# A change to a kernel

A Trainium2 kernel in Tile. Each change is traced through the code before it is run; then its result is given, and at the end why.

## The inputs

From the reference program:

~~~python
kernel_name = 'mk_hybrid_d2_jaxref_r8_b82ba6'
~~~

The reference program's inputs, by name, type and shape:

~~~text
L0_attn_a_x: float32 [4, 512, 256]
L0_attn_a_wq: float32 [256, 3072]
L0_attn_a_wkv_a: float32 [256, 128]
L0_attn_a_kv_norm_w: float32 [64]
L0_attn_a_wkv_b: float32 [64, 4096]
L0_attn_a_wo: float32 [2048, 256]
L0_attn_b_g_norm: float32 [256]
L0_attn_b_Wq: float32 [256, 2048]
L0_attn_b_Wkv: float32 [256, 256]
L0_attn_b_Wout: float32 [2048, 256]
L0_attn_b_g_out: float32 [256]
L0_ffn_weight: float32 [256, 256]
L0_ffn_scale: float32 [256]
L1_attn_a_Wq: float32 [256, 128]
L1_attn_a_Wk: float32 [256, 128]
L1_attn_a_Wv: float32 [256, 256]
L1_attn_a_Wg: float32 [256, 256]
L1_attn_a_Wgk1: float32 [256, 16]
L1_attn_a_Wgk2: float32 [16, 128]
L1_attn_a_bgk2: float32 [128]
L1_attn_a_norm_w: float32 [16]
L1_attn_a_Wo: float32 [256, 256]
L1_attn_b_lora_start_indices: int32 [4]
L1_attn_b_Wq: float32 [256, 256]
L1_attn_b_Aq: float32 [4, 16, 256]
L1_attn_b_Bq: float32 [4, 256, 16]
L1_attn_b_Wk: float32 [256, 256]
L1_attn_b_Ak: float32 [4, 16, 256]
L1_attn_b_Bk: float32 [4, 256, 16]
L1_attn_b_Wv: float32 [256, 256]
L1_attn_b_Av: float32 [4, 16, 256]
L1_attn_b_Bv: float32 [4, 256, 16]
L1_attn_b_Wo: float32 [256, 256]
L1_attn_b_Ao: float32 [4, 16, 256]
L1_attn_b_Bo: float32 [4, 256, 16]
L1_ffn_workspace: float32 [16, 256]
L1_ffn_compete_w: float32 [16, 256]
L1_ffn_compete_b: float32 [16]
L1_ffn_write_w: float32 [256, 256]
L1_ffn_write_b: float32 [256]
L1_ffn_in_proj_w: float32 [768, 256]
L1_ffn_in_proj_b: float32 [768]
L1_ffn_out_proj_w: float32 [256, 256]
L1_ffn_out_proj_b: float32 [256]
L1_ffn_ig_w: float32 [1, 256]
L1_ffn_ig_b: float32 [1]
L1_ffn_norm_pre_w: float32 [256]
L1_ffn_norm_post_w: float32 [256]
~~~

## The kernel

This version passes the check below. Parts that the changes do not touch are left out, as marked.

~~~python
from contextlib import ExitStack, contextmanager
import numpy as np
import concourse.bass as bass
import concourse.tile as tile
from concourse import mybir
from concourse.masks import make_causal_mask, make_identity
F32 = mybir.dt.float32
I32 = mybir.dt.int32
U32 = mybir.dt.uint32
AF = mybir.ActivationFunctionType
ALU = mybir.AluOpType
AX = mybir.AxisListType
P = 128
B = 4
T = 512
D = 256
NI = T // P
NC = D // P
H = 16
class Model:
    def __init__(self, ctx, tc, a):
        self.ctx, self.tc, self.nc, self.a = ctx, tc, tc.nc, a
        nc = self.nc
        self.cp = ctx.enter_context(tc.tile_pool(name="const", bufs=1))
        self.pp, self.banks = None, {}
        self.small = ctx.enter_context(tc.tile_pool(name="small", bufs=4))
# ... lines 27 to 38 left out
        self.mask = self.cp.tile([P, P], F32, name="mask", tag="mask")
        make_causal_mask(nc, self.mask, mask_val=-1e30)
        self.ffn_w = self.load(self.cp, "ffn_w")
        self.ffn_s = self.load_row(self.cp, "ffn_s", P)
    def load(self, pool, name):
        ap = self.a[name]
        rows, cols = ap.shape
# ... lines 46 to 70 left out
    def ps(self, tag):
        tag = tag if tag in self.banks else "mm"
        return self.pp.tile([P, 512], F32, name=f"ps_{tag}", tag=tag, bufs=self.banks[tag])
    def evac(self, out, in_, scale=None):
# ... lines 75 to 89 left out
        nc.scalar.activation(out, out, AF.Exp, scale=-0.5)
# ... lines 91 to 127 left out
    def mm(self, out, pairs):
        n = len(pairs)
        for k, (l, r) in enumerate(pairs):
            self.nc.tensor.matmul(out, lhsT=l, rhs=r, start=k == 0, stop=k == n - 1)
    def two(self):
        return self.pp.tile([P, 2, T], F32, name="ps_two", tag="two", bufs=self.banks["two"])
    SWAP = [(m + 16) % 32 for m in range(32)]
    def mla(self):
        nc, tc = self.nc, self.tc
        scale = (128 + 64) ** -0.5
        R = 64
        NG = H // 2
        with tc.tile_pool(name="mla_w", bufs=1) as wp, tc.tile_pool(name="mla_2", bufs=2) as p2, self.psum(
            "ps_mla", two=3, acc=2
        ):
# ... lines 143 to 154 left out
            def fold_queries(c):
                pw = self.two()
                for h in range(H):
                    self.mm(
# ... lines 159 to 162 left out
            def fold_out(g0):
                pw = self.two()
                for m in range(2):
                    for k in range(2):
                        h = 2 * (g0 + m) + k
                        self.mm(pw[k * R : (k + 1) * R, m, :D], [(wvb[:, h, :], wo[:, h, :])])
                nc.vector.tensor_scalar_mul(wy[:, g0 : g0 + 2, :], pw[:, :, :D], nw)
            def rope(dst, pa, mul):
# ... lines 171 to 176 left out
                nc.gpsimd.tensor_tensor(dst, t1, t3, op=ALU.add)
            class Seq:
                pass
            seqs = [Seq() for _ in range(B)]
            qs = {}
            def prepare(b, part):
                s = seqs[b]
                if part == 0:
                    xn = self.norm.tile([P, NI, D], F32, name="xn", tag="xn")
                    s.xt = self.norm.tile([P, NC, T], F32, name="xt", tag="xt")
                    self.layernorm(xn, self.x[b])
                    pt = self.two()
                    for c in range(NC):
                        for i in range(NI):
                            nc.tensor.transpose(
                                pt[:, c, i * P : (i + 1) * P], xn[:, i, c * P : (c + 1) * P], self.ident
                            )
                    nc.scalar.copy(s.xt, pt)
                elif part == 1:
                    pk = self.ps("acc")
                    for i in range(NI):
                        self.mm(
                            pk[:, i * R : (i + 1) * R],
                            [(s.xt[:, c, i * P : (i + 1) * P], wkv[:, c, :]) for c in range(NC)],
                        )
                    s.kv = p2.tile([P, NI, 2, R], F32, name="kv", tag="kv")
                    nc.vector.tensor_copy(s.kv[:, :, 0, :], pk[:, : NI * R].rearrange("p (i r) -> p i r", r=R))
                    sq = p2.tile([P, NI, R], F32, name="kvsq", tag="kvsq")
                    nc.vector.tensor_tensor(sq, s.kv[:, :, 0, :], s.kv[:, :, 0, :], op=ALU.mult)
                    rs = self.small.tile([P, NI], F32, name="kvrs", tag="kvrs")
                    nc.vector.tensor_reduce(rs, sq, axis=AX.X, op=ALU.add)
                    self.rpow(rs, rs, 1.0 / R, 1e-6, self.tmps())
                    for i in range(NI):
                        nc.vector.tensor_scalar_mul(s.kv[:, i, 0, :], s.kv[:, i, 0, :], rs[:, i : i + 1])
                    nc.gpsimd.tensor_copy(s.kv[:, :, 1, :], s.kv[:, :, 0, :])
                elif part == 2:
                    pa = self.ps("acc")
                    self.mm(pa, [(kpa[:, c, :], s.xt[:, c, :]) for c in range(NC)])
                    s.kpe = p2.tile([P, T], F32, name="kpe", tag="kpe")
                    rope(s.kpe, pa, scale)
                elif part == 3:
                    pt = self.ps("acc")
                    for i in range(NI):
                        nc.tensor.transpose(
                            pt[:, i * P : (i + 1) * P], s.kv[:, i, :, :].rearrange("p k r -> p (k r)"), self.ident
                        )
                    s.kvt = p2.tile([P, T], F32, name="kvt", tag="kvt")
                    nc.vector.tensor_scalar(s.kvt, pt, nw, scale, op0=ALU.mult, op1=ALU.mult)
            def queries(b, g):
                cols = slice(g * P, (g + 1) * P)
                xt = seqs[b].xt
                pq = self.two()
                self.mm(pq[:, 1, :], [(wqa[:, c, cols], xt[:, c, :]) for c in range(NC)])
                self.mm(pq[:, 0, :], [(wx[:, c, cols], xt[:, c, :]) for c in range(NC)])
# ... lines 231 to 235 left out
            def scores(b, g, i):
                s = seqs[b]
                qx, qy = qs[b, g]
                n = (i + 1) * P
                rows = slice(i * P, n)
                sc = self.two()
                for q, key, first in ((qx, s.kvt, True), (qy, s.kpe, False)):
                    for k in range(2):
                        r = slice(k * R, (k + 1) * R)
                        nc.tensor.matmul(sc[:, k, :n], lhsT=q[r, rows], rhs=key[r, :n], start=first, stop=not first)
                nc.vector.tensor_tensor(
                    sc[:, :, rows], sc[:, :, rows], self.mask.unsqueeze(1).to_broadcast([P, 2, P]), op=ALU.add
                )
                nm = self.small.tile([P, 2], F32, name="nmax", tag="nmax")
                nc.vector.tensor_reduce(nm, sc[:, :, :n], axis=AX.X, op=ALU.max, negate=True)
                pr = p2.tile([P, 2, T], F32, name="prob", tag="prob", bufs=4)
                sm = self.small.tile([P, 2], F32, name="psum_row", tag="psum_row")
                for k in range(2):
                    nc.scalar.activation(
                        pr[:, k, :n], sc[:, k, :n], AF.Exp, bias=nm[:, k : k + 1], accum_out=sm[:, k : k + 1]
                    )
                nc.vector.reciprocal(sm, sm)
                nc.gpsimd.tensor_tensor(
                    pr[:, :, :n], pr[:, :, :n], sm.unsqueeze(2).to_broadcast([P, 2, n]), op=ALU.mult
# ... lines 260 to 262 left out
            def turn(b, g, i, pr):
# ... lines 264 to 266 left out
                pt = self.two()
                for k in range(2):
                    for j in range(i + 1):
                        keys = slice(j * P, (j + 1) * P)
                        nc.tensor.transpose(pt[:, k, keys], pr[:, k, keys], self.ident)
# ... lines 272 to 274 left out
            def values(b, g):
                s, prt = seqs[b], prts.pop((b, g))
                if g == 0:
                    s.ot = p2.tile([P, NG, T], F32, name="ot", tag="ot", bufs=1)
                po = self.ps("acc")
                for j in range(NI):
                    for k in range(2):
                        nc.tensor.matmul(
                            po[k * R : (k + 1) * R, j * P :], lhsT=s.kv[:, j, 0, :], rhs=prt[:, k, j, j * P :],
                            start=j == 0, stop=j == NI - 1,
                        )
                self.evac(s.ot[:, g, :], po)
            def output(b, i):
                py = self.ps("acc")
                ot = seqs[b].ot
                self.mm(py[:, :D], [(ot[:, g, i * P : (i + 1) * P], wy[:, g, :]) for g in range(NG)])
                nc.vector.tensor_tensor(self.x[b][:, i, :], self.x[b][:, i, :], py[:, :D], op=ALU.add)
            self.logs()
            with tc.manual_schedule(engines={mybir.EngineType.PE}):
                for c in range(NC):
                    fold_queries(c)
                for part in range(4):
                    prepare(0, part)
# ... lines 298 to 301 left out
                for n in range(len(steps) + LAG + 4):
                    if n < len(steps):
# ... lines 304 to 311 left out
                        if b + 1 < B and i in (1, 3) and g in (4, 5):
                            prepare(b + 1, (g - 4) * 2 + (i == 3))
# ... lines 314 to 316 left out
                    if 0 <= m < len(steps) and steps[m][2] == NI - 1:
                        values(*steps[m][:2])
                    for late in range(2):
                        m = n - LAG - 2 - late
                        if 0 <= m < len(steps) and steps[m][1:] == (NG - 1, NI - 1):
                            output(steps[m][0], 2 * late)
                            output(steps[m][0], 2 * late + 1)
    def ffn(self):
# ... lines 325 to 327 left out
        with tc.tile_pool(name="ffn", bufs=2) as p2:
            for b in range(B):
# ... lines 330 to 332 left out
                for i in range(NI):
                    py = self.ps("mm")
                    self.mm(py[:, :D], [(xt[:, c, i * P : (i + 1) * P], w[:, c, :]) for c in range(NC)])
# ... lines 336 to 355 left out
                for i in range(NI):
                    nc.vector.scalar_tensor_tensor(
                        self.x[b][:, i, :], y[:, i, :], f[:, i : i + 1], self.x[b][:, i, :],
                        op0=ALU.mult, op1=ALU.add,
# ... lines 360 to 369 left out
    def cos(self, w):
# ... lines 371 to 373 left out
        with tc.tile_pool(name="cos_2", bufs=2) as p2, self.psum("ps_cos", two=3, acc=2):
            def normed(b):
# ... lines 376 to 379 left out
                pt = self.two()
# ... lines 381 to 385 left out
            def keys(xt):
                pkv = self.two()
                for j in range(NI):
                    self.mm(
# ... lines 390 to 397 left out
                sq = p2.tile([P, NI, P], F32, name="cksq", tag="cksq", bufs=1)
                nc.vector.tensor_tensor(sq, k, k, op=ALU.mult)
                rk = self.small.tile([P, NI], F32, name="crk", tag="crk")
                nc.vector.tensor_reduce(rk, sq, axis=AX.X, op=ALU.add)
# ... lines 402 to 405 left out
            def turn(k):
                pt = self.ps("acc")
# ... lines 408 to 417 left out
            def project(t, pair):
                if pair == 0:
# ... lines 420 to 422 left out
                pq = self.two()
                for k in range(2):
                    h = t.h0 + pair * 2 + k
                    self.mm(pq[:, k, :], [(wq[:, c, h * P : (h + 1) * P], xt[:, c, :]) for c in range(NC)])
                sq = t.sq[pair] = p2.tile([P, 2, T], F32, name="csq", tag="csq")
                nc.scalar.activation(sq, pq, AF.Square)
                nc.vector.tensor_copy(t.q[:, pair * 2 : pair * 2 + 2, :], pq)
            def rows(parts):
                pr = self.ps("acc")
                for k, part in enumerate(parts):
                    nc.tensor.matmul(pr[k * 32 : (k + 1) * 32, :], lhsT=self.ones[:, :32], rhs=part, start=True, stop=True)
                return pr
            def spread_rows(r, dst):
                for pair in range(2):
                    pb = self.two()
                    for k in range(2):
                        g = slice((pair * 2 + k) * 32, (pair * 2 + k + 1) * 32)
                        nc.tensor.matmul(pb[:, k, :], lhsT=spread[g, :], rhs=r[g, :], start=True, stop=True)
                    part = dst[:, pair * 2 : pair * 2 + 2, :]
                    nc.vector.tensor_tensor(part, part, pb, op=ALU.mult)
            def query_norms(t):
                pr = rows([t.sq[k // 2][:, k % 2, :] for k in range(4)])
                t.rn = p2.tile([P, T], F32, name="crn", tag="crn")
                self.rpow(
                    t.rn, pr, 1.0 / 16, 1e-12 / 4096,
                    [p2.tile([P, T], F32, name=f"crp{k}", tag=f"crp{k}", bufs=1) for k in range(2)],
                )
            def scores(t, k, pair):
                if k == 0 and pair == 0:
                    t.es = p2.tile([P, 4, T], F32, name="es", tag="es")
                    t.o = p2.tile([P, 4, T], F32, name="cot", tag="cot", bufs=5)
                if pair == 0:
                    t.e = p2.tile([P, NI, T], F32, name="e", tag="e")
                kt = seq[t.b]["kt"]
                sc = self.two()
                for n in range(2):
                    j = pair * 2 + n
                    self.mm(sc[:, n, :], [(kt[:, j * P : (j + 1) * P], t.q[:, k, :])])
                nc.scalar.activation(t.e[:, pair * 2 : pair * 2 + 2, :], sc, AF.Exp)
            def values(t, k):
                po = self.ps("acc")
                v = seq[t.b]["v"]
                self.mm(po, [(v[:, j, :], t.e[:, j, :]) for j in range(NI)])
                nc.vector.tensor_copy(t.o[:, k, :], po)
                e2 = p2.tile([P, 2, T], F32, name="e2", tag="e2")
                nc.gpsimd.tensor_tensor(e2, t.e[:, 0:2, :], t.e[:, 2:4, :], op=ALU.add)
                nc.vector.tensor_tensor(t.es[:, k, :], e2[:, 0, :], e2[:, 1, :], op=ALU.add)
            def sums(t):
                pr = rows([t.es[:, k, :] for k in range(4)])
                t.rd = p2.tile([P, T], F32, name="crd", tag="crd", bufs=1)
                nc.vector.reciprocal(t.rd, pr)
            def output(ts):
                b = ts[0].b
                y = p2.tile([P, NI, D], F32, name="cy", tag="cy", bufs=1)
                for i in range(NI):
                    py = self.ps("acc")
                    self.mm(
                        py[:, :D],
                        [(t.o[:, k, i * P : (i + 1) * P], wo[:, t.h0 + k, :]) for t in ts for k in range(4)],
                    )
                    nc.scalar.copy(y[:, i, :], py[:, :D])
                self.layernorm(y, y)
                nc.gpsimd.tensor_tensor(y, y, w["go"].unsqueeze(1).to_broadcast([P, NI, D]), op=ALU.mult)
                nc.gpsimd.tensor_tensor(self.x[b], self.x[b], y, op=ALU.add)
            def enter(b):
                s = seq[b] = {"xt": normed(b)}
                s["k"], s["v"] = keys(s["xt"])
            self.logs()
            with tc.manual_schedule(engines={mybir.EngineType.PE}):
# ... lines 492 to 497 left out
                for n, t in enumerate(bs + [None]):
                    nxt = bs[n + 1] if n + 1 < len(bs) else None
                    prev = bs[n - 1] if n else None
                    for k in range(4):
# ... lines 502 to 504 left out
                        if nxt and k < 2:
                            if k == 0 and n % NB == NB - 2:
                                enter(nxt.b + 1) if nxt.b + 1 < B else None
                            project(nxt, k)
                            if k == 1 and nxt.h0 == 0:
                                seq[nxt.b]["kt"] = turn(seq[nxt.b]["k"])
                        if prev and k == 1:
                            sums(prev)
                        if nxt and k == 2:
                            query_norms(nxt)
                        if prev and k == 2:
                            spread_rows(prev.rd, prev.o)
                        if nxt and k == 3:
                            spread_rows(nxt.rn, nxt.q)
                        if t:
                            values(t, k)
                        if prev and k == 3 and n % NB == 0:
                            output(bs[n - NB : n])
    def gla_load(self, wp):
# ... lines 524 to 529 left out
        for c in range(NC):
            pz = self.ps("mm")
            self.mm(pz[:, :P], [(g1[:, c * P : (c + 1) * P], w["g2"])])
            self.evac(w["wz"][:, c, :], pz[:, :P])
        return w
    def gla(self, w):
# ... lines 536 to 540 left out
        with tc.tile_pool(name="gla_2", bufs=2) as p2:
            class Seq:
                pass
            seqs = [Seq() for _ in range(B)]
            def proj(out, w, xt, cols=slice(0, P)):
                self.mm(out, [(w[:, c, cols], xt[:, c, :]) for c in range(NC)])
            def prepare(b, part):
                s = seqs[b]
                if part == 0:
                    xn = self.norm.tile([P, NI, D], F32, name="xn", tag="xn")
                    s.xt = self.norm.tile([P, NC, T], F32, name="xt", tag="xt")
                    self.layernorm(xn, self.x[b])
                    pt = self.two()
                    for c in range(NC):
                        for i in range(NI):
                            nc.tensor.transpose(
                                pt[:, c, i * P : (i + 1) * P], xn[:, i, c * P : (c + 1) * P], self.ident
                            )
                    nc.scalar.copy(s.xt, pt)
                elif part == 1:
                    pz = self.ps("mm")
                    proj(pz, wz, s.xt)
                    z = p2.tile([P, T], F32, name="gz", tag="gz")
                    nc.vector.tensor_scalar_add(z, pz, bg)
                    az = p2.tile([P, T], F32, name="gaz", tag="gaz")
                    nc.scalar.activation(az, z, AF.Abs)
                    nc.scalar.activation(az, az, AF.Exp, scale=-1.0)
                    nc.scalar.activation(az, az, AF.Ln, bias=1.0)
                    nc.vector.scalar_tensor_tensor(z, z, 0.0, az, op0=ALU.min, op1=ALU.subtract)
                    s.dec = p2.tile([P, T], F32, name="gdec", tag="gdec")
                    nc.scalar.activation(s.dec, z, AF.Exp, scale=1.0 / 16)
                elif part == 2:
                    pv = self.two()
                    for c in range(NC):
                        proj(pv[:, c, :], wv, s.xt, slice(c * P, (c + 1) * P))
                    s.v = p2.tile([P, NC, T], F32, name="gv", tag="gv")
                    nc.scalar.copy(s.v, pv)
                elif part == 3:
                    pq = self.two()
                    proj(pq[:, 0, :], wq, s.xt)
                    proj(pq[:, 1, :], wk, s.xt)
                    s.qk = p2.tile([P, 2, T], F32, name="gqk", tag="gqk")
                    nc.scalar.copy(s.qk, pq)
            def gate(b):
                s = seqs[b]
                pg = self.two()
                for c in range(NC):
                    proj(pg[:, c, :], wg, s.xt, slice(c * P, (c + 1) * P))
# ... lines 589 to 592 left out
            def states(b, n):
                s = seqs[b]
                c, odd = n // 2, n % 2
                q = s.qk[:, 0, :].unsqueeze(1).to_broadcast([P, 2, T])
                k = s.qk[:, 1, :].unsqueeze(1).to_broadcast([P, 2, T])
                pvs = [self.two() for _ in range(2)]
                for r in range(4):
                    g = slice(r * 32, (r + 1) * 32)
# ... lines 601 to 604 left out
                for pv in pvs:
                    kv = p2.tile([P, 2, T], F32, name="gkv", tag="gkv")
                    nc.vector.tensor_tensor(kv, pv, k, op=ALU.mult)
                    st = p2.tile([P, 2, T], F32, name="gs", tag="gs", bufs=3)
                    for m in range(2):
                        nc.vector.tensor_tensor_scan(
                            st[:, m, :], s.dec, kv[:, m, :], 0.0, op0=ALU.mult, op1=ALU.add
                        )
                    sq = p2.tile([P, 2, T], F32, name="gqs", tag="gqs", bufs=4)
                    nc.gpsimd.tensor_tensor(sq, st, q, op=ALU.mult)
                    qs.append(sq)
                return qs
            def reads(b, n, qs):
                s = seqs[b]
                c, odd = n // 2, n % 2
                if odd == 0:
                    s.po = s.po if c else []
                    s.po.append(self.ps("acc"))
                for r in range(4):
                    nc.tensor.matmul(
                        s.po[c][r * 32 : (r + 1) * 32, :], lhsT=summ[:, odd, :], rhs=qs[r // 2][:, r % 2, :],
                        start=odd == 0, stop=odd == 1,
                    )
                if odd:
# ... lines 629 to 631 left out
                    nc.scalar.activation(s.sq[:, c, :], s.po[c], AF.Square)
                    nc.scalar.activation(s.o[:, c, :], s.po[c], AF.Copy)
            def output(b, part):
                s = seqs[b]
                if part == 0:
                    pr = self.ps("mm")
                    self.mm(pr, [(w["heads"], s.sq[:, c, :]) for c in range(NC)])
                    s.rs = p2.tile([P, T], F32, name="grs", tag="grs", bufs=1)
                    a, t = [p2.tile([P, T], F32, name=f"grp{k}", tag=f"grp{k}", bufs=1) for k in range(2)]
                    nc.vector.tensor_scalar(a, pr, 1.0 / DV, 1e-5, op0=ALU.mult, op1=ALU.add)
                    nc.scalar.activation(s.rs, a, AF.Ln)
                    nc.scalar.activation(s.rs, s.rs, AF.Exp, scale=-0.5)
                    nc.gpsimd.tensor_tensor(t, a, s.rs, op=ALU.mult)
                    nc.gpsimd.tensor_tensor(t, t, s.rs, op=ALU.mult)
                    nc.gpsimd.tensor_scalar(t, t, -0.5, 1.5, op0=ALU.mult, op1=ALU.add)
                    nc.gpsimd.tensor_tensor(s.rs, s.rs, t, op=ALU.mult)
                    for c in range(NC):
                        nc.vector.scalar_tensor_tensor(
                            s.o[:, c, :], s.o[:, c, :], nw[:, c : c + 1], s.rs, op0=ALU.mult, op1=ALU.mult
                        )
                    nc.gpsimd.tensor_tensor(s.o, s.o, s.g, op=ALU.mult)
                else:
                    self.project_add(b, s.o, wo, tag="mm")
            self.logs()
            with tc.manual_schedule(engines={mybir.EngineType.PE}):
                for part in range(4):
                    prepare(0, part)
                held = None
                for n in range(B * NB + 3):
                    b, m = n // NB, n % NB
                    if b < B:
# ... lines 663 to 665 left out
                        if b + 1 < B and m == 2:
                            for part in range(4):
                                prepare(b + 1, part)
                    if b and m == 1:
                        output(b - 1, 0)
                    if b and m == 2:
                        output(b - 1, 1)
# ... lines 673 to 675 left out
    def project_add(self, b, ot, wo, tag="acc"):
        for i in range(NI):
            py = self.ps(tag)
            cols = slice(i * P, (i + 1) * P)
            self.mm(py[:, :D], [(ot[:, c, cols], wo[:, c, :]) for c in range(NC)])
            self.nc.vector.tensor_tensor(self.x[b][:, i, :], self.x[b][:, i, :], py[:, :D], op=ALU.add)
    def ws_load(self, pool):
# ... lines 683 to 689 left out
        nc.vector.tensor_tensor(w["slots"], w["slots"], w["wb"], op=ALU.add)
        nc.vector.tensor_scalar_mul(w["ob"], w["ob"], 0.25)
        w["iota"] = pool.tile([P, T], F32, name="ws_iota", tag="ws_iota")
        nc.gpsimd.iota(
            w["iota"], pattern=[[1, T]], base=0, channel_multiplier=0, allow_small_or_imprecise_dtypes=True
        )
        w["at"] = []
        for k in range(2):
            t = pool.tile([P, NI, 4, 32], F32, name=f"ws_at{k}", tag=f"ws_at{k}")
            nc.gpsimd.memset(t, 0.0)
            w["at"].append(t)
        return w
    def ws_group(self, w, bs, p1, p2):
# ... lines 703 to 710 left out
        for k, b in enumerate(bs):
            self.layernorm(xf[k], self.x[b])
        slots = w["slots"]
        yield
        for rnd in range(2):
            sq = []
            for k in range(nb):
                pt = self.two()
# ... lines 719 to 726 left out
                sq.append(s)
            yield
            pl, pn = self.ps("acc"), self.ps("acc")
            for po, lhs, rhs in ((pn, None, sq), (pl, w["cw"], xt)):
                for c in range(NC):
                    for k in range(nb):
                        nc.tensor.matmul(
                            po[k * 32 : (k + 1) * 32, :], lhsT=self.ones[:, :32] if lhs is None else lhs[:, c, :],
# ... lines 735 to 744 left out
            idf, wt, nm, sm = tile([R, 8], "idf"), tile([R, 4], "wt"), tile([R, 1], "nm"), tile([R, 1], "sm")
            nc.vector.tensor_scalar_mul(nm, top[:, 0:1], -1.0)
            nc.scalar.activation(wt, top[:, 0:4], AF.Exp, bias=nm, accum_out=sm)
# ... lines 748 to 750 left out
            sel = [p2.tile([R, T], F32, name=f"ws_sel{k}", tag=f"ws_sel{k}", bufs=1) for k in range(4)]
            for k in range(4):
# ... lines 753 to 755 left out
                if k == 1:
                    nc.gpsimd.tensor_tensor(sel[0], sel[0], sel[1], op=ALU.add)
            nc.vector.tensor_tensor(sel[2], sel[2], sel[3], op=ALU.add)
            nc.vector.tensor_tensor(sel[0], sel[0], sel[2], op=ALU.add)
            yield
            pt = self.ps("acc")
# ... lines 762 to 767 left out
            yield
            pg = self.ps("acc")
# ... lines 770 to 777 left out
            def turned(src, name):
                pt = self.ps("acc")
# ... lines 780 to 784 left out
            yield
            gt = turned(got, "gt")
            yield
            pw = self.ps("acc")
            self.mm(pw[:R, :D], [(gt[:, c, :], w["ww"][:, c, :]) for c in range(NC)])
            new = tile([R, D], f"new{rnd}")
            nc.vector.tensor_tensor(new, pw[:R, :D], slots[:R], op=ALU.add)
# ... lines 792 to 796 left out
            yield
            st = turned(new, "st")
            if rnd == 0:
                slots = tile([R, D], "slotb")
                nc.gpsimd.tensor_tensor(slots, new, w["wb"][:R], op=ALU.add)
            yield
            pk = self.ps("acc")
            for n, wn in enumerate(("wk", "wv")):
                for e in range(NC):
                    at = (n * NC + e) * R
                    self.mm(
                        pk[:, at : at + R], [(w[wn][:, c, e * P : (e + 1) * P], st[:, c, :]) for c in range(NC)]
                    )
            kv = tile([P, 2 * NC, R], "kv")
            nc.vector.tensor_tensor(
                kv, pk[:, : 4 * R].rearrange("p (n s) -> p n s", s=R),
                w["bkv"].unsqueeze(2).to_broadcast([P, 2 * NC, R]), op=ALU.add,
            )
            yield
            pf, pb = self.two(), self.two()
            for h in range(4):
                m, e = h % 2, h // 2
                r = slice(m * 64, m * 64 + 64)
                for c in range(NC):
                    at = (e * NC + c) * R
                    nc.tensor.matmul(
                        pf[:, m, at : at + R], lhsT=w["wq"][r, e, c * P : (c + 1) * P], rhs=kv[r, e, :],
# ... lines 824 to 833 left out
            yield
            pv = self.two()
            for k in range(nb):
                for h in range(4):
                    m, e = h % 2, h // 2
                    r, at = slice(m * 64, m * 64 + 64), (m * 2 + e) * 32
                    nc.tensor.matmul(
                        pv[at : at + 32, k // 2, k % 2 * D : (k % 2 + 1) * D],
# ... lines 842 to 844 left out
            nc.vector.tensor_tensor(
                vo, pv.rearrange("p a (k d) -> p (a k) d", d=D)[:, :nb, :],
                w["ob"].unsqueeze(1).to_broadcast([P, nb, D]), op=ALU.add,
            )
            yield
            ats = []
            for k in range(nb):
                ps = self.ps("acc")
                for i in range(NI):
                    cols = slice(i * P, (i + 1) * P)
                    self.mm(
                        ps[:, cols].rearrange("p (m e s) -> p m e s", m=2, e=2),
# ... lines 857 to 859 left out
                s3 = ps.rearrange("p (g s) -> p g s", s=32)[:, :, :S]
                mx = p2.tile([P, NI * 4], F32, name="ws_mx", tag="ws_mx")
                nc.vector.tensor_reduce(mx, s3, axis=AX.X, op=ALU.max)
                full = w["at"][k % 2].rearrange("p i h s -> p (i h) s")
                at = full[:, :, :S]
                nc.vector.tensor_tensor(at, s3, mx.unsqueeze(2).to_broadcast([P, NI * 4, S]), op=ALU.subtract)
                nc.scalar.activation(at, at, AF.Exp, scale=1.0 / 8)
                nc.vector.tensor_reduce(mx, at, axis=AX.X, op=ALU.add)
                nc.vector.reciprocal(mx, mx)
                nc.gpsimd.tensor_tensor(at, at, mx.unsqueeze(2).to_broadcast([P, NI * 4, S]), op=ALU.mult)
                ats.append(w["at"][k % 2])
                yield
            atts = []
            for k in range(nb):
                pt = self.ps("acc")
# ... lines 875 to 880 left out
                atts.append(att)
                yield
            for k in range(nb):
                py = self.two().rearrange("p a (i d) -> p (a i) d", d=D)
                for i in range(NI):
                    self.mm(py[:, i, :], [(atts[k][:, i * P : (i + 1) * P], vo[:, k, :])])
                nc.vector.tensor_tensor(xf[k], xf[k], py, op=ALU.add)
# ... lines 888 to 895 left out
                if rnd == 1:
                    nc.gpsimd.tensor_tensor(self.x[bs[k]], self.x[bs[k]], xf[k], op=ALU.add)
                yield
    def ws(self, w):
        nc, tc = self.nc, self.tc
        with tc.tile_pool(name="ws_1", bufs=1) as p1, tc.tile_pool(name="ws_2", bufs=2) as p2:
# ... lines 902 to 905 left out
    def merge(gens, late):
        n, left = 0, dict(enumerate(gens))
        while left:
            for k in list(left):
                if n >= k * late and next(left[k], left) is left:
                    del left[k]
            n += 1
    ONE = 16
    def lora_load(self, wp):
        nc = self.nc
        st = wp.tile([P, 4], I32, name="lo_st", tag="lo_st")
        nc.sync.dma_start(out=st, in_=self.a["lo_starts"].partition_broadcast(P))
        w = {n: self.load(wp, f"lo_{n}") for n in ("aqk", "bqk", "wqk", "avo", "bvo", "wvo", "lidx")}
        w["cos"], w["sin"] = self.load(wp, "rope16_c"), self.load(wp, "rope16_s")
        stf = wp.tile([P, 4], F32, name="lo_stf", tag="lo_stf")
        nc.vector.tensor_copy(stf, st)
        cnt = wp.tile([P, B], F32, name="lo_cnt", tag="lo_cnt")
        for b in range(B):
            le = wp.tile([P, 4], F32, name=f"lo_le{b}", tag=f"lo_le{b}")
            nc.vector.tensor_scalar(le, stf, float(b), None, op0=ALU.is_le)
            nc.vector.tensor_reduce(cnt[:, b : b + 1], le, axis=AX.X, op=ALU.add)
        nc.vector.tensor_scalar(cnt, cnt, 1.0, 0.0, op0=ALU.subtract, op1=ALU.max)
        w["lm"] = lm = wp.tile([P, B], F32, name="lo_lm", tag="lo_lm")
        nc.vector.tensor_scalar(lm, cnt, 3.0, w["lidx"], op0=ALU.min, op1=ALU.is_equal)
        return w
# ... lines 931 to 937 stand in the diff
                for _ in self.lora_steps(w, range(B), p1, p2):
                    pass
    def lora_steps(self, w, order, p1, p2):
        nc, ONE = self.nc, self.ONE
        DK, G = 16, H // 4
        lm, cos, sin = w["lm"], w["cos"], w["sin"]
        wide, vv, nmt = [], [], []
        for s in range(2):
            t = p1.tile([P, 2, H, 32], F32, name=f"lo_wide{s}", tag=f"lo_wide{s}")
            nc.gpsimd.memset(t, 0.0)
            nc.gpsimd.memset(t[:, 1, :, ONE : ONE + 1], 1.0)
            wide.append(t)
            t = p1.tile([P, NI, H, 32], F32, name=f"lo_v{s}", tag=f"lo_v{s}")
            nc.gpsimd.memset(t, 0.0)
            nc.gpsimd.memset(t[:, :, :, ONE : ONE + 1], 1.0)
            vv.append(t)
            t = p1.tile([P, NI, P], F32, name=f"lo_nm{s}", tag=f"lo_nm{s}")
            nc.gpsimd.memset(t, 0.0)
            nmt.append(t)
        class Seq:
            pass
# ... lines 959 to 965 stand in the diff
            am = p2.tile([P, D], F32, name=f"lo_am{n}", tag=f"lo_am{n}")
            nc.vector.tensor_scalar_mul(am, w[f"a{n}"], lm[:, s.b : s.b + 1])
            pw = self.two()
            for c in range(NC):
                self.mm(pw[:, c, :], [(am[:, c * P : (c + 1) * P], w[f"b{n}"])])
            wb = p2.tile([P, NC, 512], F32, name=f"lo_w{n}b", tag=f"lo_w{n}b")
            nc.vector.tensor_tensor(wb, w[f"w{n}"], pw, op=ALU.add)
            return wb
        def norm(s):
            xn = self.norm.tile([P, NI, D], F32, name="xn", tag="xn")
            s.xt = self.norm.tile([P, NC, T], F32, name="xt", tag="xt")
            self.layernorm(xn, self.x[s.b])
            pt = self.two()
            for c in range(NC):
# ... lines 980 to 982 left out
            s.qk = p2.tile([P, 2, G, T], F32, name="lo_t", tag="lo_t")
        def project(s, i):
            cols = slice(i * P, (i + 1) * P)
            pq = self.two()
            self.mm(pq[:, 0, :], [(s.xt[:, c, cols], s.wqk[:, c, :]) for c in range(NC)])
            self.mm(pq[:, 1, :D], [(s.xt[:, c, cols], s.wvo[:, c, :D]) for c in range(NC)])
            pr = pq[:, 0, :].rearrange("p (g f) -> p g f", f=8)
            t = [p2.tile([P, 2, 2, H, 8], F32, name=f"lo_r{m}", tag=f"lo_r{m}") for m in range(2)]
            for m, ang in enumerate((cos, sin)):
                nc.vector.tensor_tensor(
                    t[m].rearrange("p n e h f -> p (n e h) f"), pr,
                    ang[:, i, :].unsqueeze(1).to_broadcast([P, 4 * H, 8]), op=ALU.mult,
# ... lines 995 to 998 left out
            nc.gpsimd.tensor_tensor(wd[:, :, :, 8:16], t[1][:, :, 0], t[0][:, :, 1], op=ALU.add)
        def turn(s, i):
            pt = self.two()
            for n in range(2):
                for g in range(G):
                    nc.tensor.transpose(
                        pt[:, n, g * P : (g + 1) * P],
                        wide[i % 2][:, n, g * 4 : (g + 1) * 4, :].rearrange("p h d -> p (h d)"), self.ident,
                    )
            nc.scalar.copy(s.qk[:, :, :, i * P : (i + 1) * P], pt.rearrange("p n (g t) -> p n g t", t=P))
        def prepare(s, part):
            if part == 0:
                norm(s)
                s.wqk = adapted(s, "qk")
            elif part == 1:
                s.wvo = adapted(s, "vo")
            elif part < 7:
                if part < 6:
# ... lines 1017 to 1065 stand in the diff
            nc.scalar.copy(s.og, po)
# ... lines 1067 to 1073 stand in the diff
            rd = self.small.tile([P, NI, 4], F32, name="lo_rd", tag="lo_rd")
            nc.vector.reciprocal(rd, pt[:, :, :, ONE])
            nc.vector.tensor_tensor(
                s.on[:, :, g * 4 : (g + 1) * 4, :], pt[:, :, :, :DK],
                rd.unsqueeze(3).to_broadcast([P, NI, 4, DK]), op=ALU.mult,
            )
        def output(s, part):
            if part == 0:
                pt = self.two()
                on = s.on.rearrange("p i h d -> p i (h d)")
                for c in range(NC):
                    for i in range(NI):
                        nc.tensor.transpose(pt[:, c, i * P : (i + 1) * P], on[:, i, c * P : (c + 1) * P], self.ident)
                s.ot = p2.tile([P, NC, T], F32, name="lo_ot", tag="lo_ot", bufs=1)
                nc.scalar.copy(s.ot, pt)
            else:
                py = self.two().rearrange("p a (i d) -> p (a i) d", d=D)
                for i in range(NI):
                    self.mm(
                        py[:, i, :], [(s.ot[:, c, i * P : (i + 1) * P], s.wvo[:, c, D:]) for c in range(NC)]
                    )
                nc.vector.tensor_tensor(self.x[s.b], self.x[s.b], py, op=ALU.add)
# ... lines 1096 to 1131 stand in the diff
                out=self.a["out"][b * T : (b + 1) * T, :].rearrange("(i p) d -> p i d", p=P), in_=self.x[b]
            )
def emit(tc, aps):
    with ExitStack() as ctx:
        m = Model(ctx, tc, aps)
        four = dict(mm=2, tr=2, sc=2, acc=2)
        m.mla()
        with tc.tile_pool(name="cos_w", bufs=1) as wp:
            cos = m.cos_load(wp)
            with m.psum("ps_first", **four):
                m.ffn()
            m.cos(cos)
        with tc.tile_pool(name="late_w", bufs=1) as wp:
            ws, lora = m.ws_load(wp), m.lora_load(wp)
            with m.psum("ps_mid", two=2, acc=2, mm=2):
                with tc.tile_pool(name="gla_w", bufs=1) as gp:
# ... lines 1148 to 1150 left out
            with m.psum("ps_ws", two=2, acc=4):
                m.ws(ws)
            m.lora(lora)
            with m.psum("ps_last", two=2, acc=4):
                m.ws(ws)
        m.store()
def layout(inp):
# ... lines 1158 to 1200 left out
    two = np.eye(2, dtype=f32)
    d["gla_rep"] = np.tile(np.einsum("ij,hg->ihjg", two, eye).reshape(32, 2, H, 1), (4, 1, 1, 8)).reshape(P, -1)
    d["gla_sum"] = np.tile(np.einsum("ij,hg->hijg", two, eye)[:, None], (1, 8, 1, 1, 1)).reshape(P, -1)
# ... lines 1204 to 1211 left out
    d["lo_wqk"] = np.concatenate([halves(g["Wq"].T), halves(g["Wk"].T)], axis=1)
    d["lo_aqk"] = np.concatenate([low["q"], low["k"]])
    d["lo_bqk"] = np.block([[halves(up["q"]), zero], [zero, halves(up["k"])]])
    d["lo_wvo"] = np.concatenate([g["Wv"].T, g["Wo"].T], axis=1)
# ... lines 1216 to 1250 left out
~~~

## The check

Each version is built for the chip and then run in the instruction-level simulator with its race detector on. The run must end, and the outputs must be finite and agree with the reference within bounds. A version can fail by a data race, a semaphore race, a deadlock, NaN or inf, wrong values, a read of memory that it has not written, or a refusal by the build. The simulator fills memory that was never written with NaN and refuses most reads of bytes that still belong to an earlier tile. Tile gives a tile its slot at its first write; tiles of one tag take their slots in the order in which the code first writes them, while other ready work may be reordered; a deadlock over slots is found when the kernel is built.

## Change 1, to the kernel above

~~~diff
--- before.py
+++ after.py
@@ -931,7 +931,7 @@
     def lora(self, w):
         nc, tc = self.nc, self.tc
         with tc.tile_pool(name="lora_1", bufs=1) as p1, tc.tile_pool(name="lora_2", bufs=2) as p2, self.psum(
-            "ps_lora", two=3, acc=2
+            "ps_lora", two=4
         ):
             self.logs()
             with tc.manual_schedule(engines={mybir.EngineType.PE}):
@@ -959,7 +959,7 @@
         seqs = []
         for n, b in enumerate(order):
             s = Seq()
-            s.b, s.v = b, vv[n % 2]
+            s.b, s.v, s.ex = b, vv[n % 2], {}
             seqs.append(s)
         todo = [(s, g) for s in seqs for g in range(G)]
         def adapted(s, n):
@@ -1017,49 +1017,51 @@
                     project(s, part - 2)
                 if part > 2:
                     turn(s, part - 3)
+        def scored(keys, rows, left, right):
+            scs = [self.two() for _ in range(2)]
+            for k in range(4):
+                r = slice(k * 32, (k + 1) * 32)
+                nc.tensor.matmul(
+                    scs[k // 2][:, k % 2, : keys], lhsT=left[r, rows], rhs=right[r], start=True, stop=True
+                )
+            return scs
         def maxima(s, g, m):
-            i, pair = NI - 1 - m // 2, m % 2
+            i = NI - 1 - m
             n = (i + 1) * P
             nm = nmt[g % 2]
-            sc = self.two()
-            for k in range(2):
-                r = slice((pair * 2 + k) * 32, (pair * 2 + k + 1) * 32)
-                self.mm(sc[:, k, :n], [(s.qk[r, 0, g, i * P : n], s.qk[r, 1, g, :n])])
-            nc.vector.tensor_tensor(
-                sc[:, :, i * P : n], sc[:, :, i * P : n], self.mask.unsqueeze(1).to_broadcast([P, 2, P]), op=ALU.add
-            )
-            at = nm[:, i, pair * 64 : pair * 64 + 64].rearrange("p (k d) -> p k d", d=32)
-            nc.vector.tensor_reduce(at[:, :, ONE : ONE + 1], sc[:, :, :n], axis=AX.X, op=ALU.max, negate=True)
+            scs = scored(n, slice(i * P, n), s.qk[:, 0, g, :], s.qk[:, 1, g, :n])
+            for pair, sc in enumerate(scs):
+                nc.vector.tensor_tensor(
+                    sc[:, :, i * P : n], sc[:, :, i * P : n], self.mask.unsqueeze(1).to_broadcast([P, 2, P]),
+                    op=ALU.add,
+                )
+                at = nm[:, i, pair * 64 : pair * 64 + 64].rearrange("p (k d) -> p k d", d=32)
+                nc.vector.tensor_reduce(
+                    at[:, :, ONE : ONE + 1], sc[:, :, :n], axis=AX.X, op=ALU.max, negate=True
+                )
         def lowered(s, g):
-            pt = self.ps("acc")
+            pt = self.two()[:, 0, :]
             for i in range(NI):
                 nc.tensor.transpose(pt[:, i * P : (i + 1) * P], nmt[g % 2][:, i, :], self.ident)
             s.qm = p2.tile([P, T], F32, name="lo_qm", tag="lo_qm")
             nc.vector.tensor_tensor(s.qm, s.qk[:, 0, g, :], pt, op=ALU.add)
-        def weights(s, g, m):
-            j, pair = m // 2, m % 2
+        def weights(s, g, j):
             n = T - j * P
-            if m == 0:
-                s.ex = []
-            if pair == 0:
-                s.ex.append(p2.tile([P, 4, n], F32, name=f"lo_ex{j}", tag=f"lo_ex{j}", bufs=1 + (j == 0)))
-            ex = s.ex[j]
-            sc = self.two()
-            for k in range(2):
-                r = slice((pair * 2 + k) * 32, (pair * 2 + k + 1) * 32)
-                self.mm(sc[:, k, :n], [(s.qk[r, 1, g, j * P : (j + 1) * P], s.qm[r, j * P :])])
-            hs = slice(pair * 2, pair * 2 + 2)
-            nc.scalar.activation(ex[:, hs, :], sc[:, :, :n], AF.Exp, scale=0.25)
-            nc.gpsimd.affine_select(
-                out=ex[:, hs, :P], in_=ex[:, hs, :P], compare_op=ALU.is_ge, fill=0.0,
-                base=0, pattern=[[0, 2], [1, P]], channel_multiplier=-1,
-            )
+            ex = s.ex[g, j] = p2.tile([P, 4, n], F32, name=f"lo_ex{j}", tag=f"lo_ex{j}", bufs=1 + (j == 0))
+            scs = scored(n, slice(j * P, (j + 1) * P), s.qk[:, 1, g, :], s.qm[:, j * P :])
+            for pair, sc in enumerate(scs):
+                hs = slice(pair * 2, pair * 2 + 2)
+                nc.scalar.activation(ex[:, hs, :], sc[:, :, :n], AF.Exp, scale=0.25)
+                nc.gpsimd.affine_select(
+                    out=ex[:, hs, :P], in_=ex[:, hs, :P], compare_op=ALU.is_ge, fill=0.0,
+                    base=0, pattern=[[0, 2], [1, P]], channel_multiplier=-1,
+                )
         def values(s, g):
-            po = self.ps("acc")
+            po = self.two()[:, 0, :]
             for j in range(NI):
                 for k in range(4):
                     nc.tensor.matmul(
-                        po[k * 32 : (k + 1) * 32, j * P :], lhsT=s.v[:, j, g * 4 + k, :], rhs=s.ex[j][:, k, :],
+                        po[k * 32 : (k + 1) * 32, j * P :], lhsT=s.v[:, j, g * 4 + k, :], rhs=s.ex[g, j][:, k, :],
                         start=j == 0, stop=j == NI - 1,
                     )
             s.og = p2.tile([P, T], F32, name="lo_og", tag="lo_og")
@@ -1067,7 +1069,7 @@
         def divided(s, g):
             if g == 0:
                 s.on = p2.tile([P, NI, H, DK], F32, name="lo_on", tag="lo_on", bufs=1)
-            pt = self.ps("acc")
+            pt = self.two()[:, 0, :]
             for i in range(NI):
                 nc.tensor.transpose(pt[:, i * P : (i + 1) * P], s.og[:, i * P : (i + 1) * P], self.ident)
             pt = pt.rearrange("p (i h d) -> p i h d", i=NI, h=4)
@@ -1096,36 +1098,34 @@
         for part in range(7):
             prepare(seqs[0], part)
             yield
-        for m in range(8):
+        for m in range(NI):
             maxima(*todo[0], m)
             yield
         lowered(*todo[0])
-        for n in range(len(todo) + 1):
+        at = (0, 2, 4, 5, 7, 8, 10)
+        for n in range(len(todo) + 2):
             s, g = todo[n] if n < len(todo) else (None, None)
             nxt = todo[n + 1] if n + 1 < len(todo) else None
-            prev = todo[n - 1] if n else None
-            ahead = None
-            if s and g < G - 1 and s is not seqs[-1]:
-                ahead = seqs[seqs.index(s) + 1]
-            for m in range(10):
-                if nxt and m < 8:
+            prev = todo[n - 1] if 0 < n <= len(todo) else None
+            last = todo[n - 2] if n > 1 else None
+            for m in range(NI):
+                if nxt:
                     maxima(*nxt, m)
-                if s and m >= 2:
-                    weights(s, g, m - 2)
-                if prev and m == 2:
+                if prev and m == 0:
+                    values(*prev)
+                if s:
+                    weights(s, g, m)
+                    if s is not seqs[-1] and g * NI + m in at:
+                        prepare(seqs[seqs.index(s) + 1], at.index(g * NI + m))
+                if prev and m == 1:
                     divided(*prev)
-                if ahead and m in (4, 6, 8):
-                    part = g * 3 + m // 2 - 2
-                    if part < 7:
-                        prepare(ahead, part)
-                if prev and prev[1] == G - 1 and m in (4, 7):
-                    output(prev[0], m == 7)
+                if prev and prev[1] == G - 1 and m == 3:
+                    output(prev[0], 0)
+                if last and last[1] == G - 1 and m == 0:
+                    output(last[0], 1)
                 yield
-            if s:
-                values(s, g)
             if nxt:
                 lowered(*nxt)
-            yield
     def store(self):
         for b in range(B):
             self.nc.sync.dma_start(
~~~

### Trace

1. Hunks in order.
   - `lora`: PSUM goes from `two=3, acc=2` to `two=4`.
   - `s.ex` becomes a dict.
   - New `scored` takes two `two` tiles and issues four K=32 matmuls.
   - `maxima` runs once per i over both pairs, on `nmt[g % 2]`.
   - `lowered`, `values` and `divided` take `self.two()[:, 0, :]` in place of `ps("acc")`.
   - `weights` runs once per j, with `ex` keyed by `(g, j)`, tags `lo_ex{j}`.
   - The driver loop has 4 trips of m instead of 10. `values` moves to the next n, `prepare` follows the table `at`, `output(.,0)` moves to m == 3, and `output(.,1)` moves to the n after that at m == 0.

2. PSUM space. A `two` tile is 2 × 512 × 4 = 4096 bytes, two banks of 2 KiB. Four slots fill 8 banks; before it was 3·2 + 2 = 8. Does any `ps("acc")` remain under this context, where `banks` would have neither "acc" nor "mm"? `adapted`, `norm`, `project`, `turn`, `output` and the three changed functions all use `two()`. The bodies of `logs` and `layernorm` are left out. No failing call is printed.

3. `scored`, banks. For k = 0..3 the row tiles start at partitions 0, 32, 64, 96, and the outputs are `scs[0]` halves 0 and 1, then `scs[1]` halves 0 and 1. These are four separate banks. The Trainium skill warns that different row tiles writing one bank × quadrant collide; here no two of the four share a bank. A slot is reused only after the vector or scalar reader of its old tile. Shapes: for maxima m = 0, i = 3, n = 512, lhsT is [32, 128], rhs `right[r]` is [32, 512], and the output is [128, 512], which is one bank. For m = 3, n = 128. For weights j = 3, n = 128 and `s.qm[:, 384:]` is 128 wide. All match.

4. `has_written` in the shared banks. Each score matmul has `start=True` on its own bank. In `values`, output partitions k*32 are separate quadrants, each with `start` at j == 0 over the full 512 columns, and later j add to `j * P :`. Clearing goes by bank × quadrant, so the groups stay independent.

5. `lo_ex` slots. `lo_ex0` has 2, the others have 1. At n = 1, m = 0 the order is `maxima`, `values(todo[0])`, `weights(todo[1], 0)`. `values` reads all four `ex` of todo[0] before `lo_ex1` is written again at m = 1. Keys: `s.ex[g, j]` was written in trip n, for the same s and g, and is read in trip n+1 through `prev`. At n = 4, `prev` is (seq 0, g 3) and its own dict is used. This closes.

6. `s.qm`, `nmt`, `vv`. `lowered(nxt)` ends trip n and its `qm` is used in trip n+1; nothing overwrites it between. `nmt[g % 2]` is filled for `nxt` over m = 0..3, then transposed. `vv[0]` of seq 0 is last read by `values` at n = 4, m = 0; seq 2 writes it from part 2 on, at n = 5. This is in order.

7. `s.qk` readiness. Part 6 of the next sequence, the last `turn`, falls at position 10 (g = 2, m = 2). `maxima` for its g = 0 starts in trip g = 3. The order holds.

8. Adapted weights. `wb = p2.tile([P, NC, 512], ... tag=f"lo_w{n}b")` sits in `lora_2` with `bufs=2`, so `lo_wvob` has two slots. Its readers are `project` (`s.wvo[:, c, :D]`) and `output(s, 1)` (`s.wvo[:, c, D:]`). Is seq 0's tile finished before seq 2's is needed? By hand:
   - `prepare(seqs[0], 1)` takes slot A.
   - n = 0, m = 2 (position 2, index 1): `prepare(seqs[1], 1)` takes slot B.
   - n = 4 (s = seq 1, g = 0), m = 2: `prepare(seqs[2], 1)` creates the third `lo_wvob`. Its first write, the vector `tensor_tensor(wb, w, pw)`, needs slot A, which still awaits `output(seqs[0], 1)`. Slot B awaits seq 1's later `output`.
   - n = 4, m = 3: `output(seqs[0], 0)`, which does not read `wvo`.
   - n = 5 (g = 1), m = 0: `last = todo[3]`, which is (seq 0, 3), so `output(last[0], 1)` is due in this trip.

9. Order inside n = 5, m = 0. The text is `maxima(todo[6], 0)`, `values(todo[4])`, `weights(seq 1, 1, 0)`, then `g * NI + m` = 4 is in `at` with index 2, so `prepare(seqs[2], 2)` is called. That is `project(seqs[2], 0)`, whose matmul reads `s.wvo[:, c, :D]` of seq 2. Only after it comes `if last and last[1] == G - 1 and m == 0: output(last[0], 1)`.

10. Can the cycle be escaped? TensorE is under `tc.manual_schedule(engines={mybir.EngineType.PE})`, so its instructions keep the code's order. The project matmul waits for the vector write of seq 2's `wb`. That write waits for slot A. Slot A is released only after the output matmuls of seq 0, which stand behind the project matmul on TensorE. Reordering vector work does not help, since the missing accessor is on TensorE. A free slot B would, but seq 1's `output(., 1)` comes at n = 9.

11. Cross-check with the old schedule. At n = 4 the old loop ran part 1 at m = 6, `output(prev[0], 1)` at m = 7 and part 2 at m = 8. The slot came free one trip before the project that needed its successor. The new order reverses those two, so the two-slot count that sufficed no longer does.

12. Remaining places. `lo_wqkb` has only `project` as reader, and seq 0's are over before seq 2's tile. `lo_on` (one slot): `output(seq 0, 0)` at n = 4, m = 3 precedes `divided(seq 1, 0)` at n = 5, m = 1. `lo_ot`: part 1 at n = 5 precedes the next part 0 at n = 8. The loop ends at n = 17 with `last = todo[15]`, so the last output is emitted.

13. Weighing. Banks, shapes, keys and the other tags close. The `lo_wvob` cycle of steps 8 to 10 follows from fixed TensorE order and holds on every schedule. It should be met while slots are assigned at build time, before any value is computed. The forecast is a deadlock over slots.

Verdict before the run: it deadlocks (chance of passing: 4 in 100).

### Result

The version deadlocked.

~~~text
DeadlockException: Deadlock detected!
Tile lo_wvob_10839 (needed by I-10840, InstTensorTensor from kernel.py::972) is waiting for a slot of tag 'lo_wvob' (without tag= or offset=, a tile's tag is its name) of pool 'lora_2' (bufs=2); all of that tag's slots are held by lo_wvob_10228, lo_wvob_9980.
If the tiles on a line above must be live at the same time, raise bufs= for their tag or give some of them another tag.
  line 1248, in kernel: nc = build(arrays)
  line 1242, in build: with tile.TileContext(nc) as tc:
~~~

## Trying a fix

Steps 8 to 10 found this fault. lo_wvob_10839, needed by I-10840 (kernel.py::972), is sequence 2's adapted tile; lo_wvob_10228 and lo_wvob_9980 fill the bufs=2 slots. Repair needs sequence 0's output(last[0], 1) ahead of project(seqs[2], 0) on TensorE; reordering there needs no third tile.

~~~diff
--- before.py
+++ after.py
@@ -1114,4 +1114,6 @@
                 if prev and m == 0:
                     values(*prev)
+                if last and last[1] == G - 1 and m == 0:
+                    output(last[0], 1)
                 if s:
                     weights(s, g, m)
@@ -1122,6 +1124,4 @@
                 if prev and prev[1] == G - 1 and m == 3:
                     output(prev[0], 0)
-                if last and last[1] == G - 1 and m == 0:
-                    output(last[0], 1)
                 yield
             if nxt:
~~~

At n = 5 and n = 9 the output matmuls now precede the project that needs the new lo_wvob, so its slot can come free. No space is added. The main risk is adapted's pw, which holds one two slot from n = 4, m = 2 until that output; three slots remain, and scored needs only two together. The old loop likewise kept a pw across its part 1 and output. A second hidden fault is possible but less likely. Chance of passing: 86 in 100.

The patched version passed the check.

The pass confirms that issuing `output(last[0], 1)` before the projection frees the `lo_wvob` slot in time, and that the three remaining `two` slots suffice while `pw` is held; the patched version was not run on a chip. The patch cures the fault for the check by reordering TensorE work. It gives up the projection's place ahead of that output at n = 5 and n = 9. It also puts the output ahead of the score matmuls of `weights` in the same trip, which the slot does not require. The rest of the change stays. The same line mends both trips.

## Why change 1 failed

The deciding rule is that an engine kept in code order must issue the last reader of a slot's old tile before the first reader of the tile that takes the slot. It rests on the printed `manual_schedule` call and on Tile's slots. Before the change, part 1 at m = 6, `output(prev[0], m == 7)` at m = 7 and part 2 at m = 8 protected the two slots.

On a chip. The build stops while the instructions are being ordered, so no program exists and nothing reaches a chip.

The trace in hindsight. The forecast of a deadlock over slots was right. Steps 8 to 10 decided it, and they hold. Step 11's comparison with m = 6, 7, 8 recounts correctly.

Step 2 left one doubt open, on the omitted bodies of `logs` and `layernorm`. The patched version's pass settles that for the simulator, and with it the bank, `lo_ex`, `lo_on` and `lo_ot` checks, since it shares those lines. The trace named no second fault, and the run of the patched version showed none.

To carry over. When a software pipeline is rescheduled and one engine keeps code order, list for each rotating tag the last use of a tile whose slot a later tile will need. Where that use is on the engine that keeps code order, check that it is issued before the first instruction there that writes the later tile or waits for a write of it, also within a single trip.
